# Rework of the two-group start-up: FFN unit order separated from accumulation order, spare PSUM banks used for the first units, pooled activation buffers, and a new weight-load schedule

A Trainium2 kernel in raw Bass for eight cores, reviewed for correctness before it was run.

## The reference

~~~python
import numpy as np
import jax
import jax.numpy as jnp
def _softmax(x, axis=-1):
    return jax.nn.softmax(x, axis=axis)
def _gelu(x):
    return jax.nn.gelu(x, approximate=True)
def _silu(x):
    return jax.nn.silu(x)
def _sigmoid(x):
    return jax.nn.sigmoid(x)
def _layernorm(x, axis=-1, eps=1e-5):
    m = jnp.mean(x, axis=axis, keepdims=True)
    v = jnp.var(x, axis=axis, keepdims=True)
    return (x - m) / jnp.sqrt(v + eps)
def _scatter_add(tgt, idx, src, axis=0):
    return tgt.at[idx].add(src)
def _segment_sum(src, seg, n):
    return jax.ops.segment_sum(src, seg, n)
kernel_name = 'mk_prb_d1_jaxref_1024_3d6b6d'
def setup_inputs(seed: int = 0):
    np.random.seed(seed)
    _w = jnp.asarray
    def _L0_attn_setup():
        import jax, jax.numpy as jnp
        import numpy as np
        D_K = 128
        key = jax.random.key(seed)
        ks = jax.random.split(key, 5)
        B, T, D = (4, 2048, 1024)
        scale = 0.02
        return {'x': jax.random.normal(ks[0], (B, T, D), dtype=jnp.float32), 'Wq': jax.random.normal(ks[1], (D, D_K), dtype=jnp.float32) * scale, 'Wk': jax.random.normal(ks[2], (D, D_K), dtype=jnp.float32) * scale, 'Wv': jax.random.normal(ks[3], (D, D_K), dtype=jnp.float32) * scale, 'Wo': jax.random.normal(ks[4], (D_K, D), dtype=jnp.float32) * scale}
    _L0_attn_in = _L0_attn_setup()
    def _L0_ffn_setup():
        import jax, jax.numpy as jnp
        import numpy as np
        B, S, D_MODEL, D_FF = (4, 2048, 1024, 4096)
        def _quantum_transform(hidden, theta, w_real, w_imag):
            imag = w_imag * jnp.sin(theta + hidden * 0.1)
            quantum_phase = jnp.cos(theta) * w_real + jnp.sin(theta) * w_imag
            return hidden + quantum_phase * imag * 0.1
        key = jax.random.key(seed)
        ks = jax.random.split(key, 8)
        return {'x': jax.random.normal(ks[0], (B, S, D_MODEL), dtype=jnp.float32), 'W1': jax.random.normal(ks[1], (D_MODEL, D_FF), dtype=jnp.float32) * (1.0 / np.sqrt(D_MODEL)), 'b1': jnp.zeros((D_FF,), dtype=jnp.float32), 'quantum_phases': jax.random.normal(ks[2], (D_FF,), dtype=jnp.float32) * (2.0 * np.pi), 'quantum_weights_real': jax.random.normal(ks[3], (D_FF,), dtype=jnp.float32) * 0.1, 'quantum_weights_imag': jax.random.normal(ks[4], (D_FF,), dtype=jnp.float32) * 0.1, 'W2': jax.random.normal(ks[5], (D_FF, D_MODEL), dtype=jnp.float32) * (1.0 / np.sqrt(D_FF)), 'b2': jnp.zeros((D_MODEL,), dtype=jnp.float32)}
    _L0_ffn_in = _L0_ffn_setup()
    _d = {
        "L0_attn_x": _L0_attn_in["x"],
        "L0_attn_Wq": _L0_attn_in["Wq"],
        "L0_attn_Wk": _L0_attn_in["Wk"],
        "L0_attn_Wv": _L0_attn_in["Wv"],
        "L0_attn_Wo": _L0_attn_in["Wo"],
        "L0_ffn_W1": _L0_ffn_in["W1"],
        "L0_ffn_b1": _L0_ffn_in["b1"],
        "L0_ffn_quantum_phases": _L0_ffn_in["quantum_phases"],
        "L0_ffn_quantum_weights_real": _L0_ffn_in["quantum_weights_real"],
        "L0_ffn_quantum_weights_imag": _L0_ffn_in["quantum_weights_imag"],
        "L0_ffn_W2": _L0_ffn_in["W2"],
        "L0_ffn_b2": _L0_ffn_in["b2"],
    }
    _x0 = _d["L0_attn_x"]
    _d["L0_attn_x"] = jax.random.normal(jax.random.fold_in(jax.random.key(seed), 1), (16, 2048, 1024), dtype=_x0.dtype)
    del _x0
    return _d
def reference(L0_attn_x, L0_attn_Wq, L0_attn_Wk, L0_attn_Wv, L0_attn_Wo, L0_ffn_W1, L0_ffn_b1, L0_ffn_quantum_phases, L0_ffn_quantum_weights_real, L0_ffn_quantum_weights_imag, L0_ffn_W2, L0_ffn_b2):
    def _L0_attn_ref(x, Wq, Wk, Wv, Wo):
        import jax, jax.numpy as jnp
        import numpy as np
        D_K = 128
        Q = x @ Wq
        K = x @ Wk
        V = x @ Wv
        d_k = Q.shape[-1]
        logits = jnp.einsum('bqd,bkd->bqk', Q, K) * d_k ** (-0.5)
        T = logits.shape[-1]
        causal = jnp.triu(jnp.ones((T, T), dtype=bool), k=1)
        logits = jnp.where(causal, -jnp.inf, logits)
        attn = jax.nn.softmax(logits, axis=-1)
        out = jnp.einsum('bqk,bkd->bqd', attn, V)
        return out @ Wo
    def _L0_ffn_ref(x, W1, b1, quantum_phases, quantum_weights_real, quantum_weights_imag, W2, b2):
        import jax, jax.numpy as jnp
        import numpy as np
        B, S, D_MODEL, D_FF = (4, 2048, 1024, 4096)
        def _quantum_transform(hidden, theta, w_real, w_imag):
            imag = w_imag * jnp.sin(theta + hidden * 0.1)
            quantum_phase = jnp.cos(theta) * w_real + jnp.sin(theta) * w_imag
            return hidden + quantum_phase * imag * 0.1
        hidden = jnp.einsum('bsd,df->bsf', x, W1) + b1
        q = _quantum_transform(hidden, quantum_phases, quantum_weights_real, quantum_weights_imag)
        act = jax.nn.relu(q)
        return jnp.einsum('bsf,fd->bsd', act, W2) + b2
    x = L0_attn_x
    xn = _layernorm(x, axis=-1)
    x = x + _L0_attn_ref(xn, L0_attn_Wq, L0_attn_Wk, L0_attn_Wv, L0_attn_Wo) + _L0_ffn_ref(xn, L0_ffn_W1, L0_ffn_b1, L0_ffn_quantum_phases, L0_ffn_quantum_weights_real, L0_ffn_quantum_weights_imag, L0_ffn_W2, L0_ffn_b2)
    return x
~~~

## The kernel before

This version passed the check below.

~~~python
import math
import numpy as np
import ml_dtypes
from contextlib import ExitStack
import concourse.bass as bass
import concourse.mybir as mybir
from concourse.bass_utils import run_bass_kernel_spmd
F32 = mybir.dt.float32
BF16 = mybir.dt.bfloat16
AF = mybir.ActivationFunctionType
ALU = mybir.AluOpType
AX = mybir.AxisListType
NCORE = 8
T = 2048
D = 1024
DK = 128
DFF = 4096
NSEQ = 2
NTOK = NSEQ * T
NCD = D // 128
NCF = DFF // 128
GT = 256
NG = NTOK // GT
GPS = T // GT
QSCALE = float(DK) ** -0.5
LNEPS = 1e-5
LAG = 5
NRB = 12
XBAR = 4
WARM = 100
RELU_ACT = 8
PIECES = (1, 1, 1, 1, 2, 2, 2, 2, 4, 4, 4, 4, 4)
NPIECE = len(PIECES)
FIRST = [sum(PIECES[:p]) for p in range(NPIECE)]
PIECE_OF = [p for p in range(NPIECE) for _ in range(PIECES[p])]
MAGIC = 1.5 * 2.0 ** 23
PI_HI = 3.140625
PI_LO = math.pi - PI_HI
class Queue:
    def __init__(self, sem):
        self.sem = sem
        self.count = 0
        self.items = []
        self.passed = {}
    def after(self, *tokens):
        for tok in tokens:
            if tok is None:
                continue
            sem, value = tok
            if self.passed.get(sem.name, 0) >= value:
                continue
            self.passed[sem.name] = value
            self.items.append(lambda e, sem=sem, value=value: e.wait_ge(sem, value))
    def do(self, fn):
        self.items.append(fn)
    def mark(self, fn):
        self.count += 1
        self.items.append(lambda e: fn(e).then_inc(self.sem, 1))
        return (self.sem, self.count)
    def run(self, engine):
        for fn in self.items:
            fn(engine)
class Landing:
    def __init__(self, sem):
        self.sem = sem
        self.n = 0
    def start(self, queue, fn):
        self.n += 16
        queue.do(lambda e: fn(e).then_inc(self.sem, 16))
        return (self.sem, self.n)
def build_nc():
    nc = bass.Bass("TRN2", target_bir_lowering=False)
    def dram(name, shape, dt=F32, kind="ExternalInput"):
        return nc.dram_tensor(name, shape, dt, kind=kind).ap()
    x_in = dram("x", [NTOK, D])
    w1 = dram("w1", [D * DFF])
    w2 = dram("w2", [DFF * D])
    wqkv = dram("wqkv", [128, 3 * NCD * DK])
    wo = dram("wo", [DK, D])
    fpar = dram("fpar", [128, 4 * NCF + 8])
    b2rep = dram("b2rep", [128, D])
    maskd = dram("maskd", [128, 128], BF16)
    idn = dram("idn", [128, 128], BF16)
    out = dram("out", [NTOK, D], kind="ExternalOutput")
    with ExitStack() as ctx:
        def sbuf(name, shape, dt=F32):
            return ctx.enter_context(nc.sbuf_tensor(name, shape, dt))
        def psum(name, shape, dt=F32):
            return ctx.enter_context(nc.psum_tensor(name, shape, dt))
        def sem(name):
            return ctx.enter_context(nc.semaphore(name))
        W1_sb = sbuf("W1_sb", [128, NCD * DFF], BF16)
        W2_sb = sbuf("W2_sb", [128, NCF * D], BF16)
        Wqkv_sb = sbuf("Wqkv_sb", [128, 3 * NCD * DK], BF16)
        Wq_sb, Wk_sb, Wv_sb = (Wqkv_sb[:, i * NCD * DK:(i + 1) * NCD * DK]
                               for i in range(3))
        Wo_sb = sbuf("Wo_sb", [128, D], BF16)
        fp_sb = sbuf("fp_sb", [128, 4 * NCF + 8])
        fc_sb = fp_sb[:, 4 * NCF:4 * NCF + 8]
        Rp_sb = sbuf("Rp_sb", [128, NCF])
        ph_sb = sbuf("ph_sb", [128, NCF])
        idn_sb = sbuf("idn_sb", [128, 128], BF16)
        mask_sb = sbuf("mask_sb", [128, 128], BF16)
        X = [sbuf(f"X{i}", [128, D]) for i in range(5)]
        xn_tm = sbuf("xn_tm", [128, D], BF16)
        xn = [sbuf(f"xn{i}", [128, NCD * GT], BF16) for i in range(3)]
        Q_fm = sbuf("Q_fm", [128, GT], BF16)
        K_fm = sbuf("K_fm", [128, T], BF16)
        V_tm = sbuf("V_tm", [128, T], BF16)
        lg = sbuf("lg", [128, T])
        pr = sbuf("pr", [128, T], BF16)
        pT = sbuf("pT", [128, T], BF16)
        diag = sbuf("diag", [128, 128], BF16)
        o_fm = [sbuf(f"o_fm{i}", [128, GT], BF16) for i in range(2)]
        rb = [sbuf(f"rb{i}", [128, GT], BF16) for i in range(NRB)]
        ss = [sbuf(f"ss{i}", [128, GT], BF16) for i in range(2)]
        u2 = [sbuf(f"u2{i}", [128, GT]) for i in range(2)]
        bn = [sbuf(f"bn{i}", [128, 12]) for i in range(2)]
        mv = [sbuf(f"mv{i}", [128, 2]) for i in range(2)]
        rs = [sbuf(f"rs{i}", [128, 2]) for i in range(2)]
        mx = sbuf("mx", [128, 8])
        sm = [sbuf(f"sm{i}", [128, 2]) for i in range(2)]
        psO = [psum(f"psO{i}", [128, 512]) for i in range(4)]
        psW = [psum(f"psW{i}", [128, 512]) for i in range(2)]
        psA = [psum(f"psA{i}", [128, 512]) for i in range(2)]
        pe = Queue(sem("s_pe"))
        dve = Queue(sem("s_dve"))
        act = Queue(sem("s_act"))
        pool = Queue(sem("s_pool"))
        sp = Queue(sem("s_sp"))
        land = lambda name: Landing(sem(name))
        l_const = land("l_const")
        l_idn = land("l_idn")
        l_mask = land("l_mask")
        l_b2 = [land(f"l_b2_{i}") for i in range(5)]
        l_w1 = [land(f"l_w1_{i}") for i in range(NPIECE)]
        l_w2 = [land(f"l_w2_{i}") for i in range(NPIECE)]
        l_wqkv = land("l_wqkv")
        l_xt = land("l_xt")
        l_pt = land("l_pt")
        l_wo = land("l_wo")
        l_x = [land(f"l_x{i}") for i in range(5)]
        l_o = [[land(f"l_o{i}{h}") for h in range(2)] for i in range(5)]
        t_x = {}
        def load_x(tile, buf, *free):
            sp.after(*free)
            t_x[tile] = l_x[buf].start(sp, lambda e: e.dma_start(
                X[buf][:], x_in[tile * 128:(tile + 1) * 128, :]))
        t_const = l_const.start(act, lambda e: e.dma_start(fp_sb[:], fpar))
        t_idn = l_idn.start(act, lambda e: e.dma_start(idn_sb[:], idn))
        load_x(0, 0)
        load_x(1, 1)
        load_x(2, 2, t_x[1])
        load_x(3, 3)
        t_mask = l_mask.start(sp, lambda e: e.dma_start(mask_sb[:], maskd))
        t_w1, t_w2 = {}, {}
        def load_w1(p):
            cols = NCD * PIECES[p] * 128
            src = w1[FIRST[p] * 128 * D:FIRST[p] * 128 * D + 128 * cols].rearrange(
                "(p c) -> p c", p=128)
            dst = W1_sb[:, FIRST[p] * D:FIRST[p] * D + cols]
            t_w1[p] = l_w1[p].start(pool, lambda e: e.dma_start(dst, src))
        def load_w2(p):
            cols = PIECES[p] * D
            src = w2[FIRST[p] * 128 * D:FIRST[p] * 128 * D + 128 * cols].rearrange(
                "(p c) -> p c", p=128)
            dst = W2_sb[:, FIRST[p] * D:FIRST[p] * D + cols]
            t_w2[p] = l_w2[p].start(pool, lambda e: e.dma_start(dst, src))
        def w1_block(c, k):
            p = PIECE_OF[c]
            at = FIRST[p] * D + (k * PIECES[p] + c - FIRST[p]) * 128
            return W1_sb[:, at:at + 128]
        pool.after(t_x[0])
        load_w1(0)
        load_w1(1)
        t_ones = dve.mark(lambda e: e.memset(diag[:], 1.0))
        pe.after(t_ones)
        def idle_work(n):
            for _ in range(n):
                pe.do(lambda e: e.matmul(psW[1][:, 0:128], diag[:], diag[:], start=True,
                                         stop=True, skip_group_check=True))
        idle_work(WARM)
        b1c = fp_sb[:, 0:NCF]
        thc = fp_sb[:, NCF:2 * NCF]
        wrc = fp_sb[:, 2 * NCF:3 * NCF]
        wic = fp_sb[:, 3 * NCF:4 * NCF]
        tmp = [lg[:, i * NCF:(i + 1) * NCF] for i in range(6)]
        act.do(lambda e: e.preload_act_table_set("trig_and_small"))
        def angles():
            dve.after(t_const)
            k0 = dve.mark(lambda e: e.tensor_scalar(
                tmp[0], thc, 1.0 / math.pi, MAGIC, ALU.mult, ALU.add))
            dve.after(k0)
            k1 = dve.mark(lambda e: e.tensor_scalar(
                tmp[0], tmp[0], MAGIC, None, ALU.subtract))
            dve.after(k1)
            k2 = dve.mark(lambda e: e.scalar_tensor_tensor(
                tmp[1], tmp[0], -PI_HI, thc, ALU.mult, ALU.add))
            dve.after(k2)
            k3 = dve.mark(lambda e: e.scalar_tensor_tensor(
                tmp[1], tmp[0], -PI_LO, tmp[1], ALU.mult, ALU.add))
            act.after(k3)
            act.do(lambda e: e.activation(tmp[2], tmp[1], AF.Sin))
            t_sc = act.mark(lambda e: e.activation(
                tmp[3], tmp[1], AF.Sin, bias=fc_sb[:, 0:1]))
            return t_sc
        def phases(t_sc):
            dve.after(t_sc)
            k4 = dve.mark(lambda e: e.tensor_tensor(tmp[4], tmp[3], wrc, ALU.mult))
            k5 = dve.mark(lambda e: e.tensor_tensor(tmp[5], tmp[2], wic, ALU.mult))
            dve.after(k5)
            k6 = dve.mark(lambda e: e.tensor_tensor(tmp[4], tmp[4], tmp[5], ALU.add))
            dve.after(k6)
            t_rp = dve.mark(lambda e: e.scalar_tensor_tensor(
                Rp_sb[:], tmp[4], 0.1, wic, ALU.mult, ALU.mult))
            t_ph = dve.mark(lambda e: e.scalar_tensor_tensor(
                ph_sb[:], b1c, 0.1, tmp[1], ALU.mult, ALU.add))
            return t_rp, t_ph
        bank_no = [0]
        bank_free = [None, None]
        def take_bank():
            b = bank_no[0] % 2
            bank_no[0] += 1
            return b, bank_free[b]
        t_xn = {}
        xn_buf = [g % 3 for g in range(NG)]
        t_tm_free = {}
        f1_done = {}
        ln_ix = [0]
        def ln_stats(tile, buf):
            i = ln_ix[0] % 2
            ln_ix[0] += 1
            dve.after(t_x[tile])
            dve.do(lambda e: e.bn_stats(bn[i][:, 0:6], X[buf][:, 0:512]))
            t = dve.mark(lambda e: e.bn_stats(bn[i][:, 6:12], X[buf][:, 512:1024]))
            dve.after(t)
            t = dve.mark(lambda e: e.bn_aggr(mv[i][:], bn[i][:]))
            pool.after(t)
            t = pool.mark(lambda e: e.tensor_scalar(
                rs[i][:, 0:1], mv[i][:, 1:2], LNEPS, None, ALU.add))
            pool.after(t, t_const)
            t = pool.mark(lambda e: e.tensor_tensor(
                rs[i][:, 1:2], rs[i][:, 0:1], fc_sb[:, 1:2], ALU.pow))
            return i, t
        def ln_norm(buf, st, tm, tm_key):
            i, t = st
            dve.after(t, t_tm_free.get(tm_key))
            return dve.mark(lambda e: e.tensor_scalar(
                tm, X[buf][:], mv[i][:, 0:1], rs[i][:, 1:2],
                ALU.subtract, ALU.mult))
        def ln_transpose(tile, tm, tm_key, t_norm, copier):
            g, tt = divmod(tile, 2)
            b, free = take_bank()
            ps = psA[b][:].bitcast(BF16)
            pe.after(t_norm, t_idn, free)
            for k in range(NCD):
                fn = lambda e, k=k: e.transpose(
                    ps[:, k * 128:(k + 1) * 128], tm[:, k * 128:(k + 1) * 128],
                    idn_sb[:])
                if k < NCD - 1:
                    pe.do(fn)
            t = pe.mark(fn)
            t_tm_free[tm_key] = t
            copier.after(t, f1_done[g - 3] if g >= 3 else None)
            dst = xn[xn_buf[g]][:].rearrange("p (k n) -> p k n", k=NCD)[
                :, :, tt * 128:(tt + 1) * 128]
            src = ps.rearrange("p (k n) -> p k n", k=NCD)
            t_xn[g, tt] = bank_free[b] = copier.mark(
                (lambda e: e.copy(dst, src)) if copier is act else
                (lambda e: e.tensor_copy(dst, src)))
        def ln_move(tile, t_norm):
            g, tt = divmod(tile, 2)
            dst = xn[xn_buf[g]][:].rearrange("p (k n) -> p k n", k=NCD)[
                :, :, tt * 128:(tt + 1) * 128]
            sp.after(t_norm, f1_done[g - 3] if g >= 3 else None)
            t_xn[g, tt] = t_tm_free["tm"] = l_xt.start(
                sp, lambda e: e.dma_start_transpose(dst, xn_tm[:]))
        t_q, t_k, t_v = {}, {}, {}
        def qk(g):
            b, free = take_bank()
            xg = xn[xn_buf[g]]
            pe.after(t_xn[g, 0], t_xn[g, 1], *wqkv_token, free)
            for col, w in ((0, Wq_sb), (GT, Wk_sb)):
                for k in range(NCD):
                    fn = lambda e, k=k, col=col, w=w: e.matmul(
                        psA[b][:, col:col + GT], w[:, k * DK:(k + 1) * DK],
                        xg[:, k * GT:(k + 1) * GT], start=(k == 0),
                        stop=(k == NCD - 1), skip_group_check=True)
                    if col == 0 or k < NCD - 1:
                        pe.do(fn)
            t = pe.mark(fn)
            pos = (g % GPS) * GT
            act.after(t)
            t_q[g] = act.mark(lambda e: e.activation(
                Q_fm[:], psA[b][:, 0:GT], AF.Copy, scale=QSCALE))
            t_k[g] = bank_free[b] = act.mark(lambda e: e.copy(
                K_fm[:, pos:pos + GT], psA[b][:, GT:2 * GT]))
        def vv(g):
            b, free = take_bank()
            xg = xn[xn_buf[g]]
            pe.after(*wqkv_token, free)
            for tt in range(2):
                for k in range(NCD):
                    fn = lambda e, k=k, tt=tt: e.matmul(
                        psA[b][:, tt * 128:(tt + 1) * 128],
                        xg[:, k * GT + tt * 128:k * GT + (tt + 1) * 128],
                        Wv_sb[:, k * DK:(k + 1) * DK], start=(k == 0),
                        stop=(k == NCD - 1), skip_group_check=True)
                    if tt == 0 or k < NCD - 1:
                        pe.do(fn)
            t = pe.mark(fn)
            pos = (g % GPS) * GT
            act.after(t)
            t_v[g] = bank_free[b] = act.mark(lambda e: e.copy(
                V_tm[:, pos:pos + GT], psA[b][:, 0:GT]))
        state = {"exp": None, "pt": None, "pv": None}
        t_max, t_exp, t_diag, t_pt, t_o = {}, {}, {}, {}, {}
        wo_done = {}
        seg_w = lambda J, si: min((J % 16 + 1) * 128 - si * 512, 512)
        n_seg = lambda J: (J % 16) // 4 + 1
        def logits(J, si):
            g, half = divmod(J, 2)
            w = seg_w(J, si)
            last = si == n_seg(J) - 1
            b, free = take_bank()
            pe.after(t_q[g], t_k[g], t_mask, t_idn, free)
            fn = lambda e: e.matmul(
                psA[b][:, 0:w], Q_fm[:, half * 128:(half + 1) * 128],
                K_fm[:, si * 512:si * 512 + w], start=True, stop=not last,
                skip_group_check=True)
            if last:
                pe.do(fn)
                fn = lambda e: e.matmul(
                    psA[b][:, w - 128:w], idn_sb[:], mask_sb[:], start=False,
                    stop=True, skip_group_check=True)
            t = pe.mark(fn)
            dve.after(t, state["exp"])
            t = dve.mark(lambda e: e.tensor_scalar(
                lg[:, si * 512:si * 512 + w], psA[b][:, 0:w], 1.0, None,
                ALU.mult, ALU.max, accum_out=mx[:, si:si + 1]))
            bank_free[b] = t
            if last:
                dve.after(t)
                t_max[J] = dve.mark(lambda e: e.tensor_reduce(
                    mx[:, 4:5], mx[:, 0:si + 1], AX.X, ALU.max, negate=True))
        def expo(J):
            n = (J % 16 + 1) * 128
            act.do(lambda e: e.preload_act_table_set("exp_and_others"))
            act.after(t_max[J], state["pt"])
            state["exp"] = t_exp[J] = act.mark(lambda e: e.activation(
                pr[:, 0:n], lg[:, 0:n], AF.Exp, bias=mx[:, 4:5],
                accum_out=sm[J % 2][:, 0:1]))
            act.do(lambda e: e.preload_act_table_set("trig_and_small"))
            dve.after(t_exp[J])
            t = dve.mark(lambda e: e.reciprocal(sm[J % 2][:, 1:2], sm[J % 2][:, 0:1]))
            if J >= 2 * (XBAR - 1):
                dve.after(t)
                state["exp"] = t_diag[J] = dve.mark(lambda e: e.tensor_scalar(
                    pr[:, 0:n], pr[:, 0:n], sm[J % 2][:, 1:2], None, ALU.mult))
                return
            dve.after(t, state["pt"])
            t_diag[J] = dve.mark(lambda e: e.tensor_scalar(
                diag[:], idn_sb[:], sm[J % 2][:, 1:2], None, ALU.mult))
        def probs_move(J):
            n = (J % 16 + 1) * 128
            dst = pT[:, 0:n].rearrange("p (c q) -> p c q", q=128)
            sp.after(t_diag[J], state["pv"])
            state["pt"] = t_pt[J, n_seg(J) - 1] = l_pt.start(
                sp, lambda e: e.dma_start_transpose(dst, pr[:, 0:n]))
        def probs_t(J, si):
            w = seg_w(J, si)
            b, free = take_bank()
            pe.after(t_diag[J], free)
            for c in range(w // 128):
                fn = lambda e, c=c: e.matmul(
                    psA[b][:, c * 128:(c + 1) * 128],
                    pr[:, si * 512 + c * 128:si * 512 + (c + 1) * 128],
                    diag[:], start=True, stop=True, skip_group_check=True)
                if c < w // 128 - 1:
                    pe.do(fn)
            state["pt"] = t = pe.mark(fn)
            act.after(t)
            t_pt[J, si] = bank_free[b] = act.mark(lambda e: e.copy(
                pT[:, si * 512:si * 512 + w], psA[b][:, 0:w]))
        def weighted(J):
            g, half = divmod(J, 2)
            qi = J % 16
            b, free = take_bank()
            pe.after(t_pt[J, n_seg(J) - 1], t_v[g], free)
            for c in range(qi + 1):
                fn = lambda e, c=c: e.matmul(
                    psA[b][:, 0:128], V_tm[:, c * 128:(c + 1) * 128],
                    pT[:, c * 128:(c + 1) * 128], start=(c == 0),
                    stop=(c == qi), skip_group_check=True)
                if c < qi:
                    pe.do(fn)
            state["pv"] = t = pe.mark(fn)
            act.after(t, wo_done[g - 2] if g >= 2 else None)
            t_o[J] = bank_free[b] = act.mark(lambda e: e.copy(
                o_fm[g % 2][:, half * 128:(half + 1) * 128], psA[b][:, 0:128]))
        passes = [(0, 0, 3), (1, 0, 5), (0, 3, 9), (1, 5, 12), (0, 9, 16),
                  (1, 12, 20), (0, 16, 25), (1, 20, 29), (0, 25, 32), (1, 29, 32)]
        passes += [(g, 0, NCF) for g in range(2, NG)]
        units = [(g, c, c == a, c == b - 1, b == NCF)
                 for g, a, b in passes for c in range(a, b)]
        NU = len(units)
        t_sin, t_stt, t_relu, t_f2 = {}, {}, {}, {}
        bank_out = [None] * 4
        res = {}
        t_res = {}
        def f1_mm(u, at, n, *ready):
            g, c = units[u][:2]
            xg = xn[xn_buf[g]]
            pe.after(t_w1[PIECE_OF[c]], *ready)
            for k in range(NCD):
                fn = lambda e, k=k: e.matmul(
                    psW[u % 2][:, at:at + n], w1_block(c, k),
                    xg[:, k * GT + at:k * GT + at + n], start=(k == 0),
                    stop=(k == NCD - 1), skip_group_check=True)
                if k < NCD - 1:
                    pe.do(fn)
            return pe.mark(fn)
        def f1(u):
            g, c = units[u][:2]
            if u == 0:
                f1_mm(0, 0, 128, t_xn[0, 0])
                f1_mm(1, 0, 128)
            if u < 2:
                t = f1_mm(u, 128, 128, t_xn[0, 1])
            else:
                t = f1_mm(u, 0, GT, t_xn[g, 0], t_xn[g, 1], t_stt[u - 2])
            f1_done[g] = t
            act.after(t, t_ph, t_stt.get(u - 2))
            t_sin[u] = act.mark(lambda e: e.activation(
                ss[u % 2][:], psW[u % 2][:, 0:GT], AF.Sin, scale=0.1,
                bias=ph_sb[:, c:c + 1]))
            if u >= 1:
                relu(u - 1)
            dve.after(t_sin[u], t_rp, t_relu[u - 2] if 2 <= u < RELU_ACT + 2 else None)
            t_stt[u] = dve.mark(lambda e: e.scalar_tensor_tensor(
                u2[u % 2][:], ss[u % 2][:], Rp_sb[:, c:c + 1],
                psW[u % 2][:, 0:GT], ALU.mult, ALU.add))
        def relu(u):
            if u in t_relu:
                return
            c = units[u][1]
            if u < RELU_ACT:
                act.after(t_stt[u])
                t_relu[u] = act.mark(lambda e: e.activation(
                    rb[u % NRB][:], u2[u % 2][:], AF.Relu, bias=b1c[:, c:c + 1]))
                return
            dve.after(t_stt[u], t_f2.get(u - NRB))
            t_relu[u] = dve.mark(lambda e: e.tensor_scalar(
                rb[u % NRB][:], u2[u % 2][:], b1c[:, c:c + 1], 0.0,
                ALU.add, ALU.max))
        def evict(g, i, done, final):
            tt, h = divmod(i, 2)
            xt = X[res[g][tt]]
            dve.after(done, t_res[g][tt] if final else None)
            partial[g, i] = bank_out[i] = dve.mark(lambda e: e.tensor_tensor(
                xt[:, h * 512:(h + 1) * 512], psO[i][:],
                xt[:, h * 512:(h + 1) * 512], ALU.add))
            return bank_out[i]
        def store(g, i, t):
            tt, h = divmod(i, 2)
            buf = res[g][tt]
            tile = 2 * g + tt
            sp.after(t)
            return l_o[buf][h].start(sp, lambda e: e.dma_start(
                out[tile * 128:(tile + 1) * 128, h * 512:(h + 1) * 512],
                X[buf][:, h * 512:(h + 1) * 512]))
        x_free = []
        partial = {}
        def wo_share(g):
            pe.after(*wo_token, t_o[2 * g], t_o[2 * g + 1])
            for i in range(4):
                tt, h = divmod(i, 2)
                fn = lambda e, i=i, tt=tt, h=h: e.matmul(
                    psO[i][:], o_fm[g % 2][:, tt * 128:(tt + 1) * 128],
                    Wo_sb[:, h * 512:(h + 1) * 512], start=False,
                    stop=False, skip_group_check=True)
                if i < 3:
                    pe.do(fn)
            wo_done[g] = pe.mark(fn)
        def f2(us):
            g = units[us[0]][0]
            first, last, final = units[us[0]][2], units[us[-1]][3], units[us[-1]][4]
            for u in us:
                pe.after(t_relu[u], t_w2[PIECE_OF[units[u][1]]])
            for i in range(4):
                tt, h = divmod(i, 2)
                if first:
                    pe.after(bank_out[i])
                for u in us:
                    c = units[u][1]
                    fn = lambda e, i=i, tt=tt, h=h, u=u, c=c: e.matmul(
                        psO[i][:], rb[u % NRB][:, tt * 128:(tt + 1) * 128],
                        W2_sb[:, c * D + h * 512:c * D + (h + 1) * 512],
                        start=first and u == us[0], stop=last and u == us[-1],
                        skip_group_check=True)
                    if u == us[-1] and (last or i == 3):
                        done = pe.mark(fn)
                    else:
                        pe.do(fn)
                if last:
                    t = evict(g, i, done, final)
                    if final:
                        t = store(g, i, t)
                        if h == 1:
                            buf = res[g][tt]
                            x_free.append((buf, (
                                (l_o[buf][0].sem, l_o[buf][0].n), t)))
            for u in us:
                t_f2[u] = done
        plan = {}
        def at(slot, fn):
            plan.setdefault(slot, []).append(fn)
        ln_state = {}
        def take_x(tile):
            buf, free = x_free.pop(0)
            load_x(tile, buf, *free)
            return buf
        def plan_ln(g):
            base = 32 * (g - 2)
            a, b = 2 * g, 2 * g + 1
            def load(tile):
                ln_state[tile] = 4 if tile == 4 else take_x(tile)
            def stats(tile):
                ln_state[tile] = (ln_state[tile], ln_stats(tile, ln_state[tile]))
            def norm(tile):
                buf, st = ln_state[tile]
                t = ln_norm(buf, st, xn_tm[:], "tm")
                ln_state[tile] = t
                x_free.append((buf, (t,)))
            def trans(tile):
                if tile >= 2 * XBAR:
                    ln_move(tile, ln_state[tile])
                else:
                    ln_transpose(tile, xn_tm[:], "tm", ln_state[tile], dve)
            if a == 4:
                ln_state[a] = 4
            else:
                at(base + 6, lambda: load(a))
            sa, na, lb, ta, sb, nb, tb = {
                2: (21, 22, 23, 25, 30, 31, 33), 3: (12, 13, 15, 30, 20, 31, 33),
            }.get(g, (10, 15, 15, 18, 22, 26, 27))
            at(base + sa, lambda: stats(a))
            at(base + na, lambda: norm(a))
            at(base + lb, lambda: load(b))
            at(base + ta, lambda: trans(a))
            at(base + sb, lambda: stats(b))
            at(base + nb, lambda: norm(b))
            at(base + tb, lambda: trans(b))
        lag = {}
        def plan_tile(J, l0, e0, t0, p0):
            for si in range(n_seg(J)):
                at(l0 + si, lambda si=si: logits(J, si))
                at(t0 + 2 * (si // 2), lambda si=si: probs_t(J, si))
            at(e0, lambda: expo(J))
            at(p0, lambda: weighted(J))
            lag[e0 + 2] = lag[e0 + 3] = 3
            lag[e0 + 4] = lag[e0 + 5] = 4
        def plan_att(g):
            base = 32 * (g - 1)
            a, b = 2 * g, 2 * g + 1
            at(base + 3, lambda: qk(g))
            at(base + 4, lambda: vv(g))
            for si in range(n_seg(a)):
                at(base + 5 + si, lambda si=si: logits(a, si))
                at(base + (16, 18, 20, 21)[si], lambda si=si: logits(b, si))
            at(base + 10, lambda: expo(a))
            at(base + 22, lambda: expo(b))
            at(base + 11, lambda: probs_move(a))
            at(base + 26, lambda: weighted(a))
            at(base + 28, lambda: probs_move(b))
            at(base + 33, lambda: weighted(b))
            few = 2 if a % 16 >= 4 else 3
            for s, e, left in ((12, 14, few), (14, 17, 3), (17, 19, 4),
                               (24, 26, few), (26, 29, 3), (29, 33, 4)):
                for slot in range(base + s, base + e):
                    lag[slot] = left
        def plan_res(g):
            base = 32 * g
            def load(tt):
                res.setdefault(g, []).append(take_x(2 * g + tt))
            for tt in range(2):
                at(base + 16 + 2 * tt, lambda tt=tt: load(tt))
                at(base + 19 + 2 * tt, lambda tt=tt: add_b2(g, tt, t_x[2 * g + tt]))
            at(base + 14, lambda: wo_share(g))
        def add_b2(g, tt, *ready):
            buf = res[g][tt]
            pool.after(*ready)
            t = l_b2[buf].start(pool, lambda e: e.dma_start(
                X[buf][:], b2rep, accum_op=ALU.add))
            t_res.setdefault(g, []).append(t)
        tms = [(xn_tm[:], "tm"), (pr[:, 0:D], "p0"), (pr[:, D:2 * D], "p1"),
               (lg[:, 1024:1536].bitcast(BF16), "lg")]
        sts, norms = {}, {}
        wqkv_token, wo_token = [], []
        def norm(tile):
            norms[tile] = ln_norm(tile, sts[tile], *tms[tile])
        def stats(tile):
            sts[tile] = ln_stats(tile, tile)
        stats(0)
        load_w2(0)
        load_w1(2)
        t_sc = angles()
        stats(1)
        load_w2(1)
        load_w1(3)
        load_w2(2)
        norm(0)
        norm(1)
        ln_transpose(0, *tms[0], norms[0], dve)
        idle_work(8)
        ln_transpose(1, *tms[1], norms[1], act)
        idle_work(6)
        t_rp, t_ph = phases(t_sc)
        stats(2)
        load_w2(3)
        load_w1(4)
        def rest_of_weights():
            load_w2(4)
            for p in range(5, NPIECE):
                load_w1(p)
                load_w2(p)
                if p == 6:
                    wqkv_token.append(l_wqkv.start(
                        pool, lambda e: e.dma_start(Wqkv_sb[:], wqkv)))
                if p == 7:
                    wo_token.append(l_wo.start(
                        pool, lambda e: e.dma_start(Wo_sb[:], wo)))
        at(0, lambda: stats(3))
        at(0, rest_of_weights)
        at(1, lambda: norm(2))
        at(2, lambda: ln_transpose(2, *tms[2], norms[2], act))
        at(2, lambda: norm(3))
        at(13, lambda: load_x(4, 4, t_stt[10]))
        def first_attention():
            state["exp"] = t_rp
            dve.after(t_tm_free["lg"], t_ph)
            state["pt"] = t_tm_free["p1"]
            act.after(t_tm_free["p0"])
        res[0], res[1] = [0, 1], [2, 3]
        for tt in range(2):
            at(56, lambda tt=tt: add_b2(0, tt, partial[0, 2 * tt], partial[0, 2 * tt + 1]))
            at(58, lambda tt=tt: add_b2(1, tt, partial[1, 2 * tt], partial[1, 2 * tt + 1]))
        for g, slot in ((0, 20), (1, 28), (2, 37)):
            at(slot, lambda g=g: qk(g))
            at(slot + 1, lambda g=g: vv(g))
        at(22, first_attention)
        plan_tile(0, 22, 23, 27, 29)
        plan_tile(1, 24, 27, 31, 32)
        plan_tile(2, 33, 34, 38, 39)
        plan_tile(3, 35, 38, 42, 43)
        plan_tile(4, 40, 43, 47, 50)
        plan_tile(5, 48, 54, 58, 62)
        at(43, lambda: wo_share(0))
        at(52, lambda: wo_share(1))
        for slot in range(13):
            lag[slot] = 1 if slot < 3 else 2
        for g in range(2, NG):
            plan_ln(g)
        for g in range(2, NG):
            if g >= XBAR - 1:
                plan_att(g)
            plan_res(g)
        pass_end = [u for u in range(NU) if units[u][3]]
        end_of = [min(e for e in pass_end if e >= u) for u in range(NU)]
        nxt = 0
        for slot in range(NU + 4):
            if slot == 3:
                relu(2)
                ln_transpose(3, *tms[3], norms[3], act)
                f2([2])
                nxt = 3
            if slot < NU:
                f1(slot)
            elif slot == NU:
                relu(NU - 1)
            for fn in plan.pop(slot, []):
                fn()
            while nxt < NU and slot - nxt >= lag.get(slot, LAG):
                end = end_of[nxt]
                if nxt < end - 2 or slot < 3:
                    f2([nxt])
                    nxt += 1
                elif slot >= end + min(3, lag.get(slot, LAG)):
                    f2(list(range(nxt, end + 1)))
                    nxt = end + 1
                else:
                    break
        assert nxt == NU and not plan
        for buf in range(5):
            for h in range(2):
                if l_o[buf][h].n:
                    sp.after((l_o[buf][h].sem, l_o[buf][h].n))
        with nc.Block() as block:
            @block.sync
            def _(e):
                sp.run(e)
            @block.gpsimd
            def _(e):
                pool.run(e)
            @block.vector
            def _(e):
                dve.run(e)
            @block.scalar
            def _(e):
                act.run(e)
            @block.tensor
            def _(e):
                pe.run(e)
    return nc
def kernel(L0_attn_x, L0_attn_Wq, L0_attn_Wk, L0_attn_Wv, L0_attn_Wo,
           L0_ffn_W1, L0_ffn_b1, L0_ffn_quantum_phases,
           L0_ffn_quantum_weights_real, L0_ffn_quantum_weights_imag,
           L0_ffn_W2, L0_ffn_b2):
    f32 = lambda a: np.ascontiguousarray(np.asarray(a, dtype=np.float32))
    x = f32(L0_attn_x)
    wq, wk, wv, wo = f32(L0_attn_Wq), f32(L0_attn_Wk), f32(L0_attn_Wv), f32(L0_attn_Wo)
    w1, w2 = f32(L0_ffn_W1), f32(L0_ffn_W2)
    b2 = f32(L0_ffn_b2)
    def by_piece(w, axes):
        return np.concatenate([np.ascontiguousarray(
            w(slice(128 * FIRST[p], 128 * (FIRST[p] + PIECES[p]))).transpose(axes)
        ).reshape(-1) for p in range(NPIECE)])
    w1r = by_piece(lambda f: w1[:, f].reshape(NCD, 128, -1), (1, 0, 2))
    w2r = by_piece(lambda f: w2[f].reshape(-1, 128, D), (1, 0, 2))
    rows = lambda w: w.reshape(NCD, 128, DK).transpose(1, 0, 2).reshape(128, NCD * DK)
    wqkv = np.ascontiguousarray(np.concatenate([rows(wq), rows(wk), rows(wv)], axis=1))
    per_feat = lambda a: f32(a).reshape(NCF, 128).T
    fpar = np.ascontiguousarray(np.concatenate(
        [per_feat(L0_ffn_b1), per_feat(L0_ffn_quantum_phases),
         per_feat(L0_ffn_quantum_weights_real),
         per_feat(L0_ffn_quantum_weights_imag)], axis=1))
    b2rep = np.ascontiguousarray(np.broadcast_to(b2.reshape(1, D), (128, D)))
    maskd = np.where(np.triu(np.ones((128, 128), dtype=bool), k=1),
                     np.float32(-1e9), np.float32(0.0)).astype(ml_dtypes.bfloat16)
    idn = np.eye(128, dtype=ml_dtypes.bfloat16)
    fcst = np.zeros((128, 8), dtype=np.float32)
    fcst[:, 0] = math.pi / 2
    fcst[:, 1] = -0.5
    fpar = np.ascontiguousarray(np.concatenate([fpar, fcst], axis=1))
    nc = build_nc()
    in_maps = []
    for i in range(NCORE):
        xc = np.ascontiguousarray(x[NSEQ * i:NSEQ * (i + 1)].reshape(NTOK, D))
        in_maps.append({
            "x": xc, "w1": w1r, "w2": w2r, "wqkv": wqkv, "wo": wo,
            "fpar": fpar, "b2rep": b2rep, "maskd": maskd, "idn": idn,
        })
    res = run_bass_kernel_spmd(nc, in_maps, core_ids=list(range(NCORE)))
    outs = [r["out"].reshape(NSEQ, T, D) for r in res.results]
    return np.ascontiguousarray(np.concatenate(outs, axis=0))
~~~

## The change

The change aims to keep the tensor engine busy while the weights are still streaming in. The first FFN products of groups 0 and 1 run ahead of their second-layer matmuls: six PSUM banks hold the first six units, and the second layer follows up to ten slots later in its own `turns` order. Activation buffers come from a free list instead of a fixed modulus, and early ReLUs alternate between the scalar and vector engines. Weight pieces are smaller at the head and issued in the order in which they are needed.

~~~diff
--- before.py
+++ after.py
@@ -26,11 +26,13 @@
 LNEPS = 1e-5
 LAG = 5
 NRB = 12
 XBAR = 4
-WARM = 100
-RELU_ACT = 8
-PIECES = (1, 1, 1, 1, 2, 2, 2, 2, 4, 4, 4, 4, 4)
+WARM = 140
+RELU_ACT = 16
+HEAD = 5
+NWIDE = 6
+PIECES = (1, 1, 1, 1, 1, 1, 2, 2, 2, 2, 2, 4, 4, 4, 4)
 NPIECE = len(PIECES)
 FIRST = [sum(PIECES[:p]) for p in range(NPIECE)]
 PIECE_OF = [p for p in range(NPIECE) for _ in range(PIECES[p])]
 MAGIC = 1.5 * 2.0 ** 23
@@ -145,14 +147,12 @@
         def load_x(tile, buf, *free):
             sp.after(*free)
             t_x[tile] = l_x[buf].start(sp, lambda e: e.dma_start(
                 X[buf][:], x_in[tile * 128:(tile + 1) * 128, :]))
-        t_const = l_const.start(act, lambda e: e.dma_start(fp_sb[:], fpar))
+        t_const = l_const.start(sp, lambda e: e.dma_start(fp_sb[:], fpar))
         t_idn = l_idn.start(act, lambda e: e.dma_start(idn_sb[:], idn))
-        load_x(0, 0)
-        load_x(1, 1)
-        load_x(2, 2, t_x[1])
-        load_x(3, 3)
+        for tile in range(4):
+            load_x(tile, tile)
         t_mask = l_mask.start(sp, lambda e: e.dma_start(mask_sb[:], maskd))
         t_w1, t_w2 = {}, {}
         def load_w1(p):
             cols = NCD * PIECES[p] * 128
@@ -169,16 +169,13 @@
         def w1_block(c, k):
             p = PIECE_OF[c]
             at = FIRST[p] * D + (k * PIECES[p] + c - FIRST[p]) * 128
             return W1_sb[:, at:at + 128]
-        pool.after(t_x[0])
-        load_w1(0)
-        load_w1(1)
         t_ones = dve.mark(lambda e: e.memset(diag[:], 1.0))
         pe.after(t_ones)
         def idle_work(n):
             for _ in range(n):
-                pe.do(lambda e: e.matmul(psW[1][:, 0:128], diag[:], diag[:], start=True,
+                pe.do(lambda e: e.matmul(psO[3][:, 0:128], diag[:], diag[:], start=True,
                                          stop=True, skip_group_check=True))
         idle_work(WARM)
         b1c = fp_sb[:, 0:NCF]
         thc = fp_sb[:, NCF:2 * NCF]
@@ -278,9 +275,9 @@
         t_q, t_k, t_v = {}, {}, {}
         def qk(g):
             b, free = take_bank()
             xg = xn[xn_buf[g]]
-            pe.after(t_xn[g, 0], t_xn[g, 1], *wqkv_token, free)
+            pe.after(t_xn[g, 0], t_xn[g, 1], t_wqkv, free)
             for col, w in ((0, Wq_sb), (GT, Wk_sb)):
                 for k in range(NCD):
                     fn = lambda e, k=k, col=col, w=w: e.matmul(
                         psA[b][:, col:col + GT], w[:, k * DK:(k + 1) * DK],
@@ -297,9 +294,9 @@
                 K_fm[:, pos:pos + GT], psA[b][:, GT:2 * GT]))
         def vv(g):
             b, free = take_bank()
             xg = xn[xn_buf[g]]
-            pe.after(*wqkv_token, free)
+            pe.after(t_wqkv, free)
             for tt in range(2):
                 for k in range(NCD):
                     fn = lambda e, k=k, tt=tt: e.matmul(
                         psA[b][:, tt * 128:(tt + 1) * 128],
@@ -397,63 +394,70 @@
             state["pv"] = t = pe.mark(fn)
             act.after(t, wo_done[g - 2] if g >= 2 else None)
             t_o[J] = bank_free[b] = act.mark(lambda e: e.copy(
                 o_fm[g % 2][:, half * 128:(half + 1) * 128], psA[b][:, 0:128]))
-        passes = [(0, 0, 3), (1, 0, 5), (0, 3, 9), (1, 5, 12), (0, 9, 16),
-                  (1, 12, 20), (0, 16, 25), (1, 20, 29), (0, 25, 32), (1, 29, 32)]
+        passes = [(0, 0, 5), (1, 0, 5), (0, 5, 10), (1, 5, 10), (0, 10, 17),
+                  (1, 10, 17), (0, 17, 25), (1, 17, 25), (0, 25, 32), (1, 25, 32)]
         passes += [(g, 0, NCF) for g in range(2, NG)]
-        units = [(g, c, c == a, c == b - 1, b == NCF)
+        units = [(0, c) for c in range(HEAD)]
+        for c in range(NCF):
+            units.append((1, c))
+            if c + HEAD < NCF:
+                units.append((0, c + HEAD))
+        units += [(g, c) for g in range(2, NG) for c in range(NCF)]
+        NU = len(units)
+        unit_of = {units[u]: u for u in range(NU)}
+        turns = [(unit_of[g, c], c == a, c == b - 1, b == NCF)
                  for g, a, b in passes for c in range(a, b)]
-        NU = len(units)
-        t_sin, t_stt, t_relu, t_f2 = {}, {}, {}, {}
+        wide = psW + psO
+        wide_ss = [ss[0][:], ss[1][:]] + [
+            lg[:, 1536 + 128 * i:1664 + 128 * i].bitcast(BF16) for i in range(NWIDE - 2)]
+        rb_free = [(i, None) for i in range(NRB)]
+        rb_of, rb_ix = {}, {}
+        t_sin, t_stt, t_relu = {}, {}, {}
         bank_out = [None] * 4
         res = {}
         t_res = {}
-        def f1_mm(u, at, n, *ready):
-            g, c = units[u][:2]
+        def f1(u):
+            g, c = units[u]
             xg = xn[xn_buf[g]]
-            pe.after(t_w1[PIECE_OF[c]], *ready)
+            bank = wide[u] if u < NWIDE else psW[u % 2]
+            sines = wide_ss[u] if u < NWIDE else ss[u % 2][:]
+            old = u - NWIDE if u < NWIDE + 2 else u - 2
+            pe.after(t_w1[PIECE_OF[c]], t_xn[g, 0], t_xn[g, 1], t_stt.get(old))
             for k in range(NCD):
                 fn = lambda e, k=k: e.matmul(
-                    psW[u % 2][:, at:at + n], w1_block(c, k),
-                    xg[:, k * GT + at:k * GT + at + n], start=(k == 0),
-                    stop=(k == NCD - 1), skip_group_check=True)
+                    bank[:, 0:GT], w1_block(c, k), xg[:, k * GT:(k + 1) * GT],
+                    start=(k == 0), stop=(k == NCD - 1), skip_group_check=True)
                 if k < NCD - 1:
                     pe.do(fn)
-            return pe.mark(fn)
-        def f1(u):
-            g, c = units[u][:2]
-            if u == 0:
-                f1_mm(0, 0, 128, t_xn[0, 0])
-                f1_mm(1, 0, 128)
-            if u < 2:
-                t = f1_mm(u, 128, 128, t_xn[0, 1])
-            else:
-                t = f1_mm(u, 0, GT, t_xn[g, 0], t_xn[g, 1], t_stt[u - 2])
+            t = pe.mark(fn)
             f1_done[g] = t
-            act.after(t, t_ph, t_stt.get(u - 2))
+            act.after(t, t_ph, t_stt.get(old))
             t_sin[u] = act.mark(lambda e: e.activation(
-                ss[u % 2][:], psW[u % 2][:, 0:GT], AF.Sin, scale=0.1,
-                bias=ph_sb[:, c:c + 1]))
+                sines, bank[:, 0:GT], AF.Sin, scale=0.1, bias=ph_sb[:, c:c + 1]))
             if u >= 1:
                 relu(u - 1)
             dve.after(t_sin[u], t_rp, t_relu[u - 2] if 2 <= u < RELU_ACT + 2 else None)
             t_stt[u] = dve.mark(lambda e: e.scalar_tensor_tensor(
-                u2[u % 2][:], ss[u % 2][:], Rp_sb[:, c:c + 1],
-                psW[u % 2][:, 0:GT], ALU.mult, ALU.add))
+                u2[u % 2][:], sines, Rp_sb[:, c:c + 1],
+                bank[:, 0:GT], ALU.mult, ALU.add))
+        def on_act(u):
+            return 0 <= u < RELU_ACT and u % 2 == 0
         def relu(u):
-            if u in t_relu:
-                return
             c = units[u][1]
-            if u < RELU_ACT:
-                act.after(t_stt[u])
+            i, free = rb_free.pop(0)
+            rb_of[u] = rb[i]
+            if on_act(u):
+                act.after(t_stt[u], free)
                 t_relu[u] = act.mark(lambda e: e.activation(
-                    rb[u % NRB][:], u2[u % 2][:], AF.Relu, bias=b1c[:, c:c + 1]))
-                return
-            dve.after(t_stt[u], t_f2.get(u - NRB))
-            t_relu[u] = dve.mark(lambda e: e.tensor_scalar(
-                rb[u % NRB][:], u2[u % 2][:], b1c[:, c:c + 1], 0.0,
-                ALU.add, ALU.max))
+                    rb_of[u][:], u2[u % 2][:], AF.Relu, bias=b1c[:, c:c + 1]))
+            else:
+                dve.after(t_stt[u], free)
+                t_relu[u] = dve.mark(lambda e: e.tensor_scalar(
+                    rb_of[u][:], u2[u % 2][:], b1c[:, c:c + 1], 0.0,
+                    ALU.add, ALU.max))
+            rb_ix[u] = i
         def evict(g, i, done, final):
             tt, h = divmod(i, 2)
             xt = X[res[g][tt]]
             dve.after(done, t_res[g][tt] if final else None)
@@ -471,9 +475,9 @@
                 X[buf][:, h * 512:(h + 1) * 512]))
         x_free = []
         partial = {}
         def wo_share(g):
-            pe.after(*wo_token, t_o[2 * g], t_o[2 * g + 1])
+            pe.after(t_wo, t_o[2 * g], t_o[2 * g + 1])
             for i in range(4):
                 tt, h = divmod(i, 2)
                 fn = lambda e, i=i, tt=tt, h=h: e.matmul(
                     psO[i][:], o_fm[g % 2][:, tt * 128:(tt + 1) * 128],
@@ -481,21 +485,22 @@
                     stop=False, skip_group_check=True)
                 if i < 3:
                     pe.do(fn)
             wo_done[g] = pe.mark(fn)
-        def f2(us):
+        def f2(ns):
+            us = [turns[n][0] for n in ns]
             g = units[us[0]][0]
-            first, last, final = units[us[0]][2], units[us[-1]][3], units[us[-1]][4]
+            first, last, final = turns[ns[0]][1], turns[ns[-1]][2], turns[ns[-1]][3]
             for u in us:
                 pe.after(t_relu[u], t_w2[PIECE_OF[units[u][1]]])
             for i in range(4):
                 tt, h = divmod(i, 2)
                 if first:
-                    pe.after(bank_out[i])
+                    pe.after(bank_out[i] if ns[0] else t_stt.get(2 + i))
                 for u in us:
                     c = units[u][1]
                     fn = lambda e, i=i, tt=tt, h=h, u=u, c=c: e.matmul(
-                        psO[i][:], rb[u % NRB][:, tt * 128:(tt + 1) * 128],
+                        psO[i][:], rb_of[u][:, tt * 128:(tt + 1) * 128],
                         W2_sb[:, c * D + h * 512:c * D + (h + 1) * 512],
                         start=first and u == us[0], stop=last and u == us[-1],
                         skip_group_check=True)
                     if u == us[-1] and (last or i == 3):
@@ -510,10 +515,13 @@
                             buf = res[g][tt]
                             x_free.append((buf, (
                                 (l_o[buf][0].sem, l_o[buf][0].n), t)))
             for u in us:
-                t_f2[u] = done
+                rb_free.append((rb_ix[u], done))
+            for fn in after_turn.pop(ns[-1], []):
+                fn()
         plan = {}
+        after_turn = {}
         def at(slot, fn):
             plan.setdefault(slot, []).append(fn)
         ln_state = {}
         def take_x(tile):
@@ -550,17 +558,19 @@
             at(base + ta, lambda: trans(a))
             at(base + sb, lambda: stats(b))
             at(base + nb, lambda: norm(b))
             at(base + tb, lambda: trans(b))
+        def usual_lag(slot):
+            return max(LAG, min(10, 10 - (slot - 36) // 5))
         lag = {}
         def plan_tile(J, l0, e0, t0, p0):
             for si in range(n_seg(J)):
                 at(l0 + si, lambda si=si: logits(J, si))
                 at(t0 + 2 * (si // 2), lambda si=si: probs_t(J, si))
             at(e0, lambda: expo(J))
             at(p0, lambda: weighted(J))
-            lag[e0 + 2] = lag[e0 + 3] = 3
-            lag[e0 + 4] = lag[e0 + 5] = 4
+            for slot, less in ((2, 2), (3, 2), (4, 1), (5, 1)):
+                lag[e0 + slot] = usual_lag(e0 + slot) - less
         def plan_att(g):
             base = 32 * (g - 1)
             a, b = 2 * g, 2 * g + 1
             at(base + 3, lambda: qk(g))
@@ -595,57 +605,58 @@
             t_res.setdefault(g, []).append(t)
         tms = [(xn_tm[:], "tm"), (pr[:, 0:D], "p0"), (pr[:, D:2 * D], "p1"),
                (lg[:, 1024:1536].bitcast(BF16), "lg")]
         sts, norms = {}, {}
-        wqkv_token, wo_token = [], []
         def norm(tile):
             norms[tile] = ln_norm(tile, sts[tile], *tms[tile])
         def stats(tile):
             sts[tile] = ln_stats(tile, tile)
+        t_sc = angles()
+        pool.after(t_sc)
+        for p in range(4):
+            load_w1(p)
         stats(0)
-        load_w2(0)
-        load_w1(2)
-        t_sc = angles()
+        load_w1(4)
+        t_rp, t_ph = phases(t_sc)
         stats(1)
-        load_w2(1)
-        load_w1(3)
-        load_w2(2)
+        load_w1(5)
+        load_w1(6)
         norm(0)
         norm(1)
-        ln_transpose(0, *tms[0], norms[0], dve)
+        ln_transpose(0, *tms[0], norms[0], act)
         idle_work(8)
-        ln_transpose(1, *tms[1], norms[1], act)
-        idle_work(6)
-        t_rp, t_ph = phases(t_sc)
+        ln_transpose(1, *tms[1], norms[1], dve)
+        idle_work(10)
         stats(2)
-        load_w2(3)
-        load_w1(4)
-        def rest_of_weights():
-            load_w2(4)
-            for p in range(5, NPIECE):
-                load_w1(p)
-                load_w2(p)
-                if p == 6:
-                    wqkv_token.append(l_wqkv.start(
-                        pool, lambda e: e.dma_start(Wqkv_sb[:], wqkv)))
-                if p == 7:
-                    wo_token.append(l_wo.start(
-                        pool, lambda e: e.dma_start(Wo_sb[:], wo)))
-        at(0, lambda: stats(3))
-        at(0, rest_of_weights)
-        at(1, lambda: norm(2))
+        load_w2(0)
+        stats(3)
+        norm(2)
+        norm(3)
+        for p in (7, -1, -2, -3, -4, 8, 9):
+            load_w1(p) if p > 0 else load_w2(-p)
+        t_wqkv = l_wqkv.start(pool, lambda e: e.dma_start(Wqkv_sb[:], wqkv))
+        for p in (-5, -6, 10, -7, 11):
+            load_w1(p) if p > 0 else load_w2(-p)
+        t_wo = l_wo.start(pool, lambda e: e.dma_start(Wo_sb[:], wo))
+        for p in (-8, -9, -10, 12, -11, 13, -12, 14, -13, -14):
+            load_w1(p) if p > 0 else load_w2(-p)
+        for slot in range(1, HEAD):
+            at(slot, lambda: idle_work(8))
         at(2, lambda: ln_transpose(2, *tms[2], norms[2], act))
-        at(2, lambda: norm(3))
+        at(3, lambda: ln_transpose(3, *tms[3], norms[3], act))
         at(13, lambda: load_x(4, 4, t_stt[10]))
         def first_attention():
             state["exp"] = t_rp
             dve.after(t_tm_free["lg"], t_ph)
             state["pt"] = t_tm_free["p1"]
             act.after(t_tm_free["p0"])
         res[0], res[1] = [0, 1], [2, 3]
-        for tt in range(2):
-            at(56, lambda tt=tt: add_b2(0, tt, partial[0, 2 * tt], partial[0, 2 * tt + 1]))
-            at(58, lambda tt=tt: add_b2(1, tt, partial[1, 2 * tt], partial[1, 2 * tt + 1]))
+        turn_of = {p: sum(b - a for _, a, b in passes[:p]) for p in range(11)}
+        for g, p in ((0, 6), (1, 7)):
+            after_turn[turn_of[p] + 2] = [lambda g=g: wo_share(g)]
+            after_turn[turn_of[p + 1] - 1] = [lambda g=g: [
+                add_b2(g, tt, partial[g, 2 * tt], partial[g, 2 * tt + 1])
+                for tt in range(2)]]
         for g, slot in ((0, 20), (1, 28), (2, 37)):
             at(slot, lambda g=g: qk(g))
             at(slot + 1, lambda g=g: vv(g))
         at(22, first_attention)
@@ -654,44 +665,35 @@
         plan_tile(2, 33, 34, 38, 39)
         plan_tile(3, 35, 38, 42, 43)
         plan_tile(4, 40, 43, 47, 50)
         plan_tile(5, 48, 54, 58, 62)
-        at(43, lambda: wo_share(0))
-        at(52, lambda: wo_share(1))
-        for slot in range(13):
-            lag[slot] = 1 if slot < 3 else 2
+        for slot in range(64):
+            lag.setdefault(slot, usual_lag(slot))
         for g in range(2, NG):
             plan_ln(g)
         for g in range(2, NG):
             if g >= XBAR - 1:
                 plan_att(g)
             plan_res(g)
-        pass_end = [u for u in range(NU) if units[u][3]]
-        end_of = [min(e for e in pass_end if e >= u) for u in range(NU)]
+        pass_end = [n for n in range(NU) if turns[n][2]]
+        end_of = [min(e for e in pass_end if e >= n) for n in range(NU)]
         nxt = 0
         for slot in range(NU + 4):
-            if slot == 3:
-                relu(2)
-                ln_transpose(3, *tms[3], norms[3], act)
-                f2([2])
-                nxt = 3
             if slot < NU:
                 f1(slot)
             elif slot == NU:
                 relu(NU - 1)
             for fn in plan.pop(slot, []):
                 fn()
             while nxt < NU and slot - nxt >= lag.get(slot, LAG):
                 end = end_of[nxt]
-                if nxt < end - 2 or slot < 3:
-                    f2([nxt])
-                    nxt += 1
-                elif slot >= end + min(3, lag.get(slot, LAG)):
-                    f2(list(range(nxt, end + 1)))
-                    nxt = end + 1
-                else:
+                ns = [nxt] if nxt < end - 2 else list(range(nxt, end + 1))
+                if len(ns) > 1 and slot < end + min(3, lag.get(slot, LAG)):
                     break
-        assert nxt == NU and not plan
+                assert all(turns[n][0] < slot for n in ns)
+                f2(ns)
+                nxt = ns[-1] + 1
+        assert nxt == NU and not plan and not after_turn
         for buf in range(5):
             for h in range(2):
                 if l_o[buf][h].n:
                     sp.after((l_o[buf][h].sem, l_o[buf][h].n))
~~~

## The check

The check is the build for the chip, then a run in the instruction-level simulator with its race detector on. The run must end, and the outputs must be finite and agree with the reference within bounds. The ways it can end:

A. it passes
B. a data race: two accesses to the same memory (SBUF, PSUM or DRAM) that nothing orders, a PSUM bank conflict among them
C. a semaphore race: a wait that different increments can meet, or an increment or clear that is not ordered with a wait and can change what the wait sees
D. deadlock or hang: instructions wait on each other for ever, whether the build finds the cycle, the simulator stops, or the run times out
E. NaN or inf turns up in an output or on the way
F. wrong values: finite, but they differ from the reference by more than the check allows
G. a read of memory that was never written or still holds another tile's data, or an access out of bounds
H. the build refuses the kernel: no space, an operand or instruction that the hardware rules do not allow, or a check of the builder such as low-precision accumulation
I. the chip stops the program with an error

## The review, before the run

**Deadlock.** Each `after` takes a token returned by an earlier `mark` or `start`, and each queue runs in emission order. Every wait therefore points backwards in one global order, and no cycle can form. The real risks are a missing or wrong token and a build-time Python error.

**Wide PSUM banks (least trusted).** `wide = psW + psO` puts units 2..5 in psO[0..3].
- The first second-layer turn waits `t_stt.get(2 + i)` before writing psO[i], which is the matching unit. `t_stt` itself follows `t_sin`, so both readers are covered.
- Turn 0 is emitted at slot 10 because the lag is 10 there, so t_stt[2..5] exist.
- Units 6 and 7 return to psW[0] and psW[1] with `old` = 0 and 1. From unit 8, `old` is u-2. PE and ACT both wait on it, so the bank and the sine buffer are both protected.
- Idle matmuls now write psO[3]. The last are emitted at slot 4, before unit 5 uses that bank at slot 5. All are PE work in order, and nobody reads psO[3] in between.

**Sines in `lg`.** Units 2..5 use columns 1536..2047. The angle temporaries use 0..191 and the tile-3 norm uses 1024..1535, so nothing overlaps. Logits reach 1536 only for query tiles 12 and up, after DVE has consumed those sines.

**u2 and ReLU.** Even units below 16 go to ACT. `t_relu[u - 2] if 2 <= u < RELU_ACT + 2` covers stt(2)..stt(17), so stt(16) waits for the last ACT ReLU, relu(14). Later reuse is all on DVE, and relu(u-1)'s wait on t_stt[u-1] orders it.

**rb free list.** relu(s-1) takes the s-th buffer at slot s. With lag 10 at most about ten of twelve are out, and the three-turn tail adds no delay because end-2+lag is at least end+3. Each reuse waits the PE `done` of its last reader. `rb_of` is keyed by unit, so late lambda lookup is correct.

**Turn against unit order.** Tracing slots 25–66 with the reduced lags gives these tight tails:
- Turns 39–41 (units 40, 42, 44) at slot 46.
- Turns 47–49 (units 49, 51, 53) at slot 54.
- Turns 54–56 (units 54, 56, 58) at slot 59.
- Turns 61–63 (units 61–63) at slot 66.

Every unit is below its slot, so the assertion holds and t_relu exists.

**after_turn.** The keys are 36, 41, 44 and 49. Turns 36 and 44 are issued singly, and 41 and 49 end their passes, so all four are popped.
- `wo_share(0)` is emitted at slot 45 with t_o[0] and t_o[1] set at slots 29 and 32. Group 0's bank group is open, so `start=False` accumulates correctly.
- `wo_share(1)` comes at slot 51, after slots 39 and 43. `weighted(4)` at slot 50 finds wo_done[0].
- `add_b2` takes the tokens of the penultimate eviction. The final eviction waits `t_res`.

**xn reuse.** Group 0's last first-layer unit is 58, and tile 6 is transposed into xn[0] at slot 62. Group 1's last is 63, with reuse from slot 82.

**X buffers.** `x_free` holds buffer 4 at slots 23, 38 and 47. Buffers 0 and 1 join at slot 59, buffer 4 at 63, and 2 and 3 at 66, so no pop finds it empty.

**LN scratch.** stats(2) and stats(3) reuse bn, mv and rs after norm(0) and norm(1) in DVE order. bn_aggr waits a later DVE count, and Pool waits bn_aggr.

**Weights and constants.** PIECES sums to 32. The signed lists with the explicit calls load w1 and w2 pieces 0..14 once each, and the host packing uses the same PIECES. `t_const` moved to SP; ACT reaches it through k3 and t_ph, and Pool waits for it directly. Each load has its own semaphore, about 62 in all against the 256 on the core, of which some are reserved.

**Space and numerics.** There are no new allocations, and the eight PSUM banks are as before. The fp32 partial sums are only regrouped.

Chances: A 88%, B 5%, C 1%, D 1%, E 1%, F 2%, G 1%, H 1%, I 0%.

Forecast: A

## The result

The version passed the check. It also gave the right result on a Trainium2 chip.

## An earlier try

An earlier version of this change failed with a data race:

~~~text
RaceCondition: Single-core race (core 0)
WRITE(u21) without proper synchronization with prior op READ(u21) which is DVE instruction #30, but this WRITE is only synchronized with DVE instructions through #29.
Prior Instruction I-705 : DVE TensorScalarPtr out=[dt.bfloat16@rb1_set:[[256, 128], [1, 256]]] in=[dt.float32@u21_set:[[256, 128], [1, 256]], dt.float32@fp_sb_set+1:[[136, 128], [1, 1]], 0] op0=AluOpType.add reverse0=False op1=AluOpType.max reverse1=False apply_transpose=False is_tensor_scalar_addr=False is_scalar_tensor_tensor=False is_tensor_tensor_scan=False negate_second_output=False  update:S[s_dve]++1
Current Instruction I-709 : DVE TensorScalarPtr out=[dt.float32@u21_set:[[256, 128], [1, 256]]] in=[dt.bfloat16@lg_set+3328:[[4096, 128], [1, 256]], dt.float32@Rp_sb_set+3:[[32, 128], [1, 1]], dt.float32@psO1_set:[[512, 128], [1, 256]]] op0=AluOpType.mult reverse0=False op1=AluOpType.add reverse1=False apply_transpose=False is_tensor_scalar_addr=False is_scalar_tensor_tensor=True is_tensor_tensor_scan=False negate_second_output=False  update:S[s_dve]++1
~~~

From that version to this one:

~~~diff
--- before.py
+++ after.py
@@ -437,7 +437,7 @@
                 sines, bank[:, 0:GT], AF.Sin, scale=0.1, bias=ph_sb[:, c:c + 1]))
             if u >= 1:
                 relu(u - 1)
-            dve.after(t_sin[u], t_rp, t_relu[u - 2] if on_act(u - 2) else None)
+            dve.after(t_sin[u], t_rp, t_relu[u - 2] if 2 <= u < RELU_ACT + 2 else None)
             t_stt[u] = dve.mark(lambda e: e.scalar_tensor_tensor(
                 u2[u % 2][:], sines, Rp_sb[:, c:c + 1],
                 bank[:, 0:GT], ALU.mult, ALU.add))
~~~

## Why

**u2 reuse, where the earlier try failed.** `u2[u % 2]` is written by the `scalar_tensor_tensor` of unit u and read by `relu(u)`. It is written again by unit u+2.

The message names both ends. The reader writes `rb1` and uses `fp_sb+1`, so it is `relu(1)`. The writer uses `Rp_sb+3`, `psO1` and `lg+3328`. That offset is 3328 bf16 elements, or fp32 column 1664, so it is the product of unit 3.

Counting DVE instructions gives the same result. `relu(1)` is the 26th marked one, and four unmarked `bn_stats` come before it, which makes #30. The product of unit 1 is #29, and `relu(1)` itself waited for it with `dve.after(t_stt[u], free)`.

When every ReLU runs on DVE, no extra wait is needed. `relu(u-1)` puts a DVE wait on `t_stt[u-1]`, which is counted after `relu(u-2)`. The product of unit u follows that wait in the queue, so the reader of its buffer is known to be finished.

Alternating engines removes that wait. `relu(2)` runs on ACT, so its wait on `t_stt[2]` sits in the ACT queue, after the sine of unit 3. Waiting for `t_sin[3]` therefore proves nothing about `relu(1)`. The earlier condition, `t_relu[u - 2] if on_act(u - 2) else None`, gives None at u = 3.

The printed version has `t_relu[u - 2] if 2 <= u < RELU_ACT + 2 else None`, which covers units 2 to 17 on either engine. From unit 17 on, `relu(u-1)` is back on DVE and the implied wait returns. The single-line difference between the failing and the passing version settles this place. The tool reported only unit 3. By the code the same pattern reaches odd units up to 15 (not run).

**Borrowed PSUM banks.** Units 2 to 5 use `psO[0..3]`. The first turn waits `bank_out[i] if ns[0] else t_stt.get(2 + i)`, and that product follows its sine, so both readers of the bank are finished. The lag of 10 puts this turn at slot 10, after all four tokens exist. With a lag of 1 to 4 the turn would come before unit 5 in the PE queue, `.get(5)` would return None without an error, and unit 5 would overwrite the partial sum in `psO[3]` (not run). Idle matmuls into `psO[3]` end at slot 4, before unit 5 in the same PE queue.

**Return to two banks.** `old = u - NWIDE if u < NWIDE + 2 else u - 2` gives 0 and 1 for units 6 and 7, then u-2. PE and ACT both wait on it. Using u-2 throughout would make unit 6 wait on unit 4, which used another bank. That wait would still cover unit 0 by count, so it would only be stricter (not run).

**Activation buffers.** Each reuse waits the PE `done` stored by `rb_free.append((rb_ix[u], done))`. `rb_of` is keyed by unit, so the late lambdas find the right buffer. An empty list would raise an error while building, and the build ended.

**Turn order.** `assert all(turns[n][0] < slot for n in ns)` and `assert nxt == NU and not plan and not after_turn` both held, so each ReLU was emitted before its turn and every hooked step ran.

**Group reuse.** Tile 6 is transposed into `xn[0]` at slot 62, and the last first-layer unit of group 0 is 58. `f1_done[0]` is read at emission, so by then it holds the last token.

**Not settled.** No run leaves out the other waits, so the evidence does not show which of them are strictly needed. It also does not show whether the earlier version would have given wrong values on a chip.

## On a chip

The check's race detector looks for unordered accesses, PSUM bank conflicts among them, which the Trainium skill's PSUM page says the hardware does not arbitrate. The simulator pass leaves open the chip's own timing. Here the chip run gave the right result, so nothing is left open on values for that run. The skill's VectorE page measures stale same-engine reads after writes without a semaphore, but the earlier try's write after a read is not covered by what is shown.

## The review in hindsight

The forecast was right. The step that covers the risky place is "covers stt(2)..stt(17)", followed by "Later reuse is all on DVE, and relu(u-1)'s wait on t_stt[u-1] orders it." That second sentence is the mechanism whose absence broke the earlier try.

The justification was incomplete. The review explained the range only by the last ACT ReLU, relu(14), and did not say why odd units, whose ReLU is on DVE, need the wait too. Reading `relu` for u = 3 shows it: `relu(2)` puts its wait on ACT, so without the wait on `t_relu[1]` DVE has waited for its own work no further than unit 1's product. By its own reasoning the narrower `on_act(u - 2)` condition could have looked sufficient. It also gave "least trusted" to the PSUM banks rather than to this buffer.

## What to carry to other kernels

When work that alternates buffers is moved to a second engine on some trips, look for waits that were implied by the moved instruction. A same-engine reuse may have been ordered only by a neighbour's wait, which moves away with the neighbour. For each reuse, name the semaphore value the writer's queue has really waited for and compare it with the reader's own count. Check the trips whose own instruction did not move as well as those whose did.
